# Final token chunk of the MoE combine: PE accumulation narrowed to the last two token tiles, a fourth count level in the expert-tile list, and the tail stores, fetches and adds rearranged

A Trainium2 kernel in raw Bass, reviewed for correctness before it was run.

## The reference

~~~python
import numpy as np
import jax
import jax.numpy as jnp
def _softmax(x, axis=-1):
    return jax.nn.softmax(x, axis=axis)
def _gelu(x):
    return jax.nn.gelu(x, approximate=True)
def _silu(x):
    return jax.nn.silu(x)
def _sigmoid(x):
    return jax.nn.sigmoid(x)
def _layernorm(x, axis=-1, eps=1e-05):
    m = jnp.mean(x, axis=axis, keepdims=True)
    v = jnp.var(x, axis=axis, keepdims=True)
    return (x - m) / jnp.sqrt(v + eps)
def _scatter_add(tgt, idx, src, axis=0):
    return tgt.at[idx].add(src)
def _segment_sum(src, seg, n):
    return jax.ops.segment_sum(src, seg, n)
kernel_name = 'mk_seq_preln_d1_jaxref_r8_c82277'
def setup_inputs(seed: int=0):
    np.random.seed(seed)
    _w = jnp.asarray
    def _L0_attn_setup():
        import jax, jax.numpy as jnp
        import numpy as np
        D_ATT_IN = 128
        NUM_HEADS = 16
        D_Q = 64
        D_V = 64
        D_MODEL = 128
        def _trunc_normal(key, shape, std):
            return jax.random.truncated_normal(key, -3.0, 3.0, shape, dtype=jnp.float32) * std
        key = jax.random.key(seed)
        k_x, k_q, k_k, k_v, k_o = jax.random.split(key, 5)
        def init_w(k, out_f, in_f):
            s = np.sqrt(2.0 / (in_f + out_f))
            return _trunc_normal(k, (out_f, in_f), s)
        return {'in_features': jax.random.normal(k_x, (4, 256, D_ATT_IN), dtype=jnp.float32), 'w_q': init_w(k_q, NUM_HEADS * D_Q, D_ATT_IN), 'w_k': init_w(k_k, NUM_HEADS * D_Q, D_ATT_IN), 'w_v': init_w(k_v, NUM_HEADS * D_V, D_ATT_IN), 'w_o': init_w(k_o, D_MODEL, NUM_HEADS * D_V)}
    _L0_attn_in = _L0_attn_setup()
    def _L0_ffn_setup():
        import jax, jax.numpy as jnp
        import numpy as np
        E, K, D, H = (8, 2, 128, 256)
        B, S = (1, 128)
        def _grouped_swiglu(x_sorted, counts, w1, w2, w3):
            if hasattr(jax.lax, 'ragged_dot'):
                gs = counts.astype(jnp.int32)
                h = jax.nn.silu(jax.lax.ragged_dot(x_sorted, w1, gs)) * jax.lax.ragged_dot(x_sorted, w3, gs)
                return jax.lax.ragged_dot(h, w2, gs)
            pos = jnp.arange(x_sorted.shape[0])
            eid = jnp.searchsorted(jnp.cumsum(counts), pos, side='right')
            out = jnp.zeros((x_sorted.shape[0], w2.shape[-1]), x_sorted.dtype)
            for e in range(w1.shape[0]):
                xm = jnp.where((eid == e)[:, None], x_sorted, 0.0)
                he = jax.nn.silu(xm @ w1[e]) * (xm @ w3[e])
                out = out + he @ w2[e]
            return out
        key = jax.random.key(seed)
        k0, k1, k2, k3, k4 = jax.random.split(key, 5)
        sD = 1.0 / np.sqrt(D)
        sH = 1.0 / np.sqrt(H)
        return {'hidden_states': jax.random.normal(k0, (B, S, D), jnp.float32), 'gate_w': jax.random.normal(k1, (E, D), jnp.float32) * sD, 'w1': jax.random.normal(k2, (E, D, H), jnp.float32) * sD, 'w2': jax.random.normal(k3, (E, H, D), jnp.float32) * sH, 'w3': jax.random.normal(k4, (E, D, H), jnp.float32) * sD}
    _L0_ffn_in = _L0_ffn_setup()
    _d = {'L0_attn_in_features': _L0_attn_in['in_features'], 'L0_attn_w_q': _L0_attn_in['w_q'], 'L0_attn_w_k': _L0_attn_in['w_k'], 'L0_attn_w_v': _L0_attn_in['w_v'], 'L0_attn_w_o': _L0_attn_in['w_o'], 'L0_ffn_gate_w': _L0_ffn_in['gate_w'], 'L0_ffn_w1': _L0_ffn_in['w1'], 'L0_ffn_w2': _L0_ffn_in['w2'], 'L0_ffn_w3': _L0_ffn_in['w3']}
    _x0 = _d['L0_attn_in_features']
    _d['L0_attn_in_features'] = jax.random.normal(jax.random.fold_in(jax.random.key(seed), 1), (4, 1024, 128), dtype=_x0.dtype)
    del _x0
    return _d
def reference(L0_attn_in_features, L0_attn_w_q, L0_attn_w_k, L0_attn_w_v, L0_attn_w_o, L0_ffn_gate_w, L0_ffn_w1, L0_ffn_w2, L0_ffn_w3):
    def _L0_attn_ref(in_features, w_q, w_k, w_v, w_o):
        import jax, jax.numpy as jnp
        import numpy as np
        D_ATT_IN = 128
        NUM_HEADS = 16
        D_Q = 64
        D_V = 64
        D_MODEL = 128
        def _trunc_normal(key, shape, std):
            return jax.random.truncated_normal(key, -3.0, 3.0, shape, dtype=jnp.float32) * std
        q = jnp.einsum('oi,bsi->bso', w_q, in_features)
        k = jnp.einsum('oi,bsi->bso', w_k, in_features)
        v = jnp.einsum('oi,bsi->bso', w_v, in_features)
        s = in_features.shape[-2]
        scores = jnp.einsum('bqd,bkd->bqk', q, k) / jnp.sqrt(jnp.asarray(k.shape[-1], q.dtype))
        causal = jnp.tril(jnp.ones((s, s), dtype=bool))
        scores = jnp.where(causal[None, :, :], scores, -jnp.inf)
        att = jax.nn.softmax(scores, axis=-1)
        ctx = jnp.einsum('bqk,bkd->bqd', att, v)
        return jnp.einsum('oi,bsi->bso', w_o, ctx)
    def _L0_ffn_ref(hidden_states, gate_w, w1, w2, w3):
        import jax, jax.numpy as jnp
        import numpy as np
        E, K, D, H = (8, 2, 128, 256)
        B, S = (1, 128)
        def _grouped_swiglu(x_sorted, counts, w1, w2, w3):
            if hasattr(jax.lax, 'ragged_dot'):
                gs = counts.astype(jnp.int32)
                h = jax.nn.silu(jax.lax.ragged_dot(x_sorted, w1, gs)) * jax.lax.ragged_dot(x_sorted, w3, gs)
                return jax.lax.ragged_dot(h, w2, gs)
            pos = jnp.arange(x_sorted.shape[0])
            eid = jnp.searchsorted(jnp.cumsum(counts), pos, side='right')
            out = jnp.zeros((x_sorted.shape[0], w2.shape[-1]), x_sorted.dtype)
            for e in range(w1.shape[0]):
                xm = jnp.where((eid == e)[:, None], x_sorted, 0.0)
                he = jax.nn.silu(xm @ w1[e]) * (xm @ w3[e])
                out = out + he @ w2[e]
            return out
        x = hidden_states.reshape(-1, D)
        N = x.shape[0]
        scores = jax.nn.softmax(x @ gate_w.T, axis=-1)
        top_scores, sel = jax.lax.top_k(scores, K)
        sel_flat = sel.T.reshape(-1)
        scores_flat = top_scores.T.reshape(-1)
        order = jnp.argsort(sel_flat, stable=True)
        tok_sorted = order % N
        scores_sorted = scores_flat[order]
        counts = jnp.bincount(sel_flat, length=E)
        x_sorted = x[tok_sorted]
        y = _grouped_swiglu(x_sorted, counts, w1, w2, w3)
        weighted = y * scores_sorted[:, None]
        out = jnp.zeros((N, D), x.dtype).at[tok_sorted].add(weighted)
        return out.reshape(hidden_states.shape)
    x = L0_attn_in_features
    x = x + _L0_attn_ref(_layernorm(x, axis=-1), L0_attn_w_q, L0_attn_w_k, L0_attn_w_v, L0_attn_w_o)
    x = x + _L0_ffn_ref(_layernorm(x, axis=-1), L0_ffn_gate_w, L0_ffn_w1, L0_ffn_w2, L0_ffn_w3)
    return x
_drawn_inputs = setup_inputs
def setup_inputs(seed=0):
    import zlib
    import numpy as np
    out = dict(_drawn_inputs(seed))
    spreads = {}
    factors = {}
    for name, (base, spread) in spreads.items():
        noise = np.random.default_rng([zlib.crc32(name.encode()), seed]).standard_normal(out[name].shape)
        drawn = base * np.exp(spread * noise) if base else spread * noise
        out[name] = jnp.asarray(drawn.astype(out[name].dtype))
    for name, factor in factors.items():
        out[name] = (out[name] * factor).astype(out[name].dtype)
    return out
~~~

## The kernel before

This version passed the check below.

Parts that the change does not touch are left out, as marked.

~~~python
from contextlib import ExitStack
import numpy as np
import concourse.bass as bass
from concourse import mybir
P = 128
B, S, D = 4, 1024, 128
E, H, K = 8, 256, 2
F_ATT = 1024
EPS = 1e-5
N_TOK = B * S
QT = S // P
N_TILES = B * QT
HALF_QT = QT // 2
ORDER = list(range(HALF_QT))
for _b in range(B):
    for _i in range(HALF_QT):
        late = [_b * QT + HALF_QT + _i]
        early = [(_b + 1) * QT + _i] if _b + 1 < B else []
        ORDER += late + early
assert sorted(ORDER) == list(range(N_TILES))
FC = F_ATT // P
GROUPS = [(a, 4) for a in range(0, N_TILES, 4)]
MOST = max(n for _, n in GROUPS)
NG = len(GROUPS)
ROWS_RING = 16
DMAS = (4, 5)
GROUPS_OF = {a + n: gr for gr, (a, n) in enumerate(GROUPS) for n in range(GROUPS[gr][1])}
ROW = D + 4
VG = D + E
COL_DEST, COL_W = D, D + 1
STRETCH = N_TOK + P
LANES = 8
OUT_LANES = 2 * LANES
MOST_TILES = (K * N_TOK + E * (P - 1)) // P
NT = MOST_TILES
LISTED = -(-NT // LANES) * LANES
SPARE = LISTED - K * N_TOK // P
HALF = 4
ROWS_HALF = K * P * sum(n for _, n in GROUPS[:HALF + 1])
NT0 = (ROWS_HALF - E * (P - 1)) // P // LANES * LANES
NEAR = 16
FAR, LATER = 6, 64
LEVELS = (HALF, FAR, len(GROUPS) - 1)
SEG = len(LEVELS) * E
NT1 = LISTED - NT0
assert (ROWS_HALF + E * (P - 1)) // P - NT0 <= NEAR
assert (K * P * sum(n for _, n in GROUPS[:FAR + 1]) + E * (P - 1)) // P <= LATER
N_PARTS = 5
REST_AT = [8, 9, 10, 12, 14, 16, 18]
M0 = NT0 // LANES
XS_ROWS = E * STRETCH + SPARE * P
YB_ROWS = K * N_TOK + (E + SPARE) * P
MASK = -3.0e38
IN_RANGE = "counts add up to K * N_TOK, and the expert number of a list entry is clamped to E - 1"
WIDE = H // P * D
SET = 2 * H
LIST0 = 4
RING, AHEAD = 4, 3
LEAD, LAG = 4, 3
FIN = 4
SOW_LAG = 5
BY_PE = 7
STORED = NT - BY_PE
NF = N_TILES // FIN
ZF = 4
CHUNKS = [(0, 2), (4, 4), (6, 4), (12, 4), (14, 4), (20, 4), (22, 4), (28, 2)]
N_EARLY, N_LATER = 5, 7
FETCH_AT = [66, 67, 68, 69, 70]
ADD_AT = [59, 61, 62, 64, 65]
def pieces(c):
    a, apart = CHUNKS[c]
    return [(a, FIN)] if apart == 2 and c < NF - 1 else [(a, 2), (a + apart, 2)]
assert all(sorted(ORDER[c * FIN:(c + 1) * FIN]) == [n + i for n, z in pieces(c) for i in range(z)] for c in range(NF))
XT_LEAD, TV_LEAD, S_LEAD = 3, 2, 1
STAT1_GROUP, STAT1_EARLY = 4, 12
WARM, WARM_ON = 5, 8
NORM1_LEAD, NORM1_BY_DVE = 4, 8
PV_LAG, X1_LAG, NORM2_LAG = 1, 2, 3
ROUTE_LAG, RANK_LAG, WEIGH_LAG = 2, 3, 4
def build(nc, x, w_q, w_k, w_v, w_o, gate_w, w1, w2, w3, out):
    f32, bf16 = mybir.dt.float32, mybir.dt.bfloat16
    i32, u32 = mybir.dt.int32, mybir.dt.uint32
    ALU, ACT, AX = mybir.AluOpType, mybir.ActivationFunctionType, mybir.AxisListType
    ds = bass.ds
    xs = nc.dram_tensor("expert_rows", (XS_ROWS, ROW), f32, kind="Internal").ap()
    yb = nc.dram_tensor("choice_rows", (YB_ROWS, D), f32, kind="Internal").ap()
    ctx = ExitStack()
    with ctx:
        def sb(name, shape, dt=f32):
            return ctx.enter_context(nc.sbuf_tensor(name, shape, dt))
        def pb(name):
            return ctx.enter_context(nc.psum_tensor(name, [P, 512], f32))
        def sem(name):
            return ctx.enter_context(nc.semaphore(name))
        X = sb("X", [P, N_TILES, VG])
        W = sb("W", [P, E * SET])
# ... lines 97 to 112 left out
        XX = sb("XX", [P, N_TILES, P])
        TL = sb("TL", [P, N_TILES, P + VG])
# ... lines 115 to 119 left out
        PT = sb("PT", [P, 2, S])
        woT = PT[:, 0, 0:FC * P].rearrange("p (c q) -> p c q", c=FC)
        MT = PT[:, 1, 0:P]
# ... lines 123 to 136 left out
        NL = len(LEVELS)
# ... lines 138 to 147 left out
        row0, wcol = sb("row0", [1, LISTED], i32), sb("wcol", [1, LIST0 + LISTED], i32)
        padrows = sb("padrows", [P, E + SPARE, ROW])
        xt = sb("xt", [P, LANES, ROW])
        xT = sb("xT", [P, RING, P])
        sil, g = sb("sil", [P, RING, H]), sb("g", [P, RING, H])
        ysb, ycol = sb("ysb", [P, OUT_LANES, D]), sb("ycol", [P, OUT_LANES, COL_W + 1 - COL_DEST])
        place_of_tok = sb("place_of_tok", [P, FIN, P])
        lowi, lowf = sb("lowi", [P, BY_PE], u32), sb("lowf", [P, BY_PE])
        pick = [B_[:, h, n * FIN * P:(n + 1) * FIN * P] for B_ in (Pr, PT) for h in range(2) for n in range(2)]
        yf = XX[:, 0:ZF * K * FIN, :].rearrange("p (z k i) d -> p z k i d", z=ZF, k=K)
        pS = [ctx.enter_context(nc.psum_tensor(f"scores{i}", [P, 1024], f32)) for i in range(2)]
        pT, (pM, pO) = [pb("turned0"), pb("turned1")], [pb("mixed"), pb("weighed")]
        bank = [pS[0][:, 0:512], pS[0][:, 512:], pS[1][:, 0:512], pS[1][:, 512:], *pT, pM, pO]
        x_head, x_next, x_mid, x_tail, x_far = sem("x_head"), sem("x_next"), sem("x_mid"), sem("x_tail"), sem("x_far")
        wqk_lo_in, wqk_hi_in, wv_in, wo_in, gw_in, w_in = sem("wqk_lo_in"), sem("wqk_hi_in"), sem("wv_in"), sem("wo_in"), sem("gw_in"), sem("w_in")
# ... lines 163 to 184 left out
        head_mm, step_mm, xT_rdy, sil_rdy, g_rdy = (
            sem("head_mm"), sem("step_mm"), sem("xT_rdy"), sem("sil_rdy"), sem("g_rdy"))
        ycol_rdy = sem("ycol_rdy")
        Wt_rdy, y_rdy = sem("Wt_rdy"), sem("y_rdy")
        y_zero, low_rdy, lowf_rdy, pick_rdy, sown_mm = (
            sem("y_zero"), sem("low_rdy"), sem("lowf_rdy"), sem("pick_rdy"), sem("sown_mm"))
        sum2 = sem("sum2")
        assert NF - N_EARLY == LAG
        yf_in = [sem(f"yf_in{j}") for j in range(ZF)]
        sum0, sum1, out_done = sem("sum0"), sem("sum1"), sem("out_done")
        N_DESTS = 2 + (NF - 2) // 2
        N_CONST, N_PADS, M_TILES = 6, 12 + K * N_DESTS, LISTED // LANES
        ov = out.rearrange("b (i p) d -> p (b i) d", p=P)
# ... lines 198 to 207 left out
        def group_at(s, lag):
            return next((gr for gr, (a, n) in enumerate(GROUPS) if a + n - 1 + lag == s), None)
        def wait(eng, semaphore, count):
            if count > 0:
                eng.wait_ge(semaphore, count)
        def has_xx(s):
            return is_tile(s + XT_LEAD)
# ... lines 215 to 218 left out
        def n_tl(s):
            return sum(has_tl(z) for z in range(-TV_LEAD, s + 1))
        def wide(u):
            return blocks(u) > HALF_QT
        pX = pS[1][:, 512:]
        assert not any(wide(u) and u % 2 for u in range(N_TILES - XT_LEAD))
        RANKS = pM[:, 0:(MOST + 1) * E]
        LAST_SLOT = N_TILES - 1 + LANES
        LAST_WIDE = N_TILES - HALF_QT
        assert RANK_LAG <= LANES
        assert LATER == STORED and BY_PE <= len(pick) and FIN * P == 512
        LAST = NF - 1
        yv = yb[0:K * N_TOK, :].rearrange("(k c p i) d -> p k c i d", k=K, c=NF, i=FIN)
        def projected(s):
            return pT[0] if s == 1 - TV_LEAD else pM
        def weighed(u):
            return (pO if u < N_TILES - 1 else pT[1])[:, 0:VG]
        PAIR = [0, 1, 7, 0, 1, 7, 6, 0]
        LAST_TURN = NT - LEAD
        ACC = [bank[7], bank[6]]
        def pair_bank(t):
            if t < LANES:
                return PAIR[t]
            return PAIR[LANES - RING + t % RING] if t < LAST_TURN else (t - LAST_TURN) % 2
        def pair_before(t):
            return next((n for n in range(t - 1, -1, -1) if pair_bank(n) == pair_bank(t)), None)
        assert pair_bank(LAST_TURN - 1) == 6 and pair_bank(LAST_TURN - 2) == 7 and LAST_TURN + 2 == STORED + SOW_LAG
        assert all(pair_before(t) == t - RING for t in range(LANES, LAST_TURN + 1))
        block = ctx.enter_context(nc.Block())
        @block.sync
        def _(sp):
            xv = x.rearrange("b (i p) d -> p b i d", p=P)
            Xv = X[:, :, 0:D].rearrange("p (b i) d -> p b i d", b=B)
            sp.dma_start(wo_sb, w_o).then_inc(wo_in, 16)
            H2 = HALF_QT // 2
# ... lines 254 to 272 left out
            for k in range(K):
                sp.dma_start(yv[:, k, LAST, :, :], padrows[:, 0:FIN, 0:D]).then_inc(y_zero, 16)
            def load(m, pads=(), between=False):
                _, firsts = nc.values_load_multi_w_load_instructions(
                    row0[0:1, ds(m * LANES, LANES)], engines=[sp.engine], min_val=0, max_val=XS_ROWS - P,
# ... lines 278 to 288 left out
            def rows_of(groups):
                for gr in groups:
                    sp.wait_ge(scattered[gr], 16 * K * GROUPS[gr][1])
            rows_of(range(HALF + 1))
            sp.wait_ge(list_rdy, 1)
# ... lines 294 to 304 left out
            def fetch(c):
                wait(sp, sum1, c - ZF + 1)
                for k in range(K):
                    sp.dma_start(yf[:, c % ZF, k, :, :], yv[:, k, c, :, :]).then_inc(yf_in[c % ZF], 16)
            def write(c):
                sp.wait_ge(sum1, c + 1)
                for n, z in pieces(c):
                    sp.dma_start(ov[:, n:n + z, :], X[:, n:n + z, 0:D]).then_inc(out_done, 16)
            def after_load(t):
                if t == FETCH_AT[0]:
                    for q in range(OUT_LANES):
                        sp.wait_ge(y_out[q], 16 * len(range(q, NT0 + NEAR, OUT_LANES)))
                if t in FETCH_AT:
                    fetch(FETCH_AT.index(t))
            with sp.Fori(M0, FETCH_AT[0] // LANES) as m:
                load(m)
            for m in range(FETCH_AT[0] // LANES, M_TILES):
                load(m, between=True)
            for c in range(N_EARLY):
                write(c)
            for q in range(OUT_LANES):
                sp.wait_ge(y_out[q], 16 * len(range(q, LATER, OUT_LANES)))
            for c in range(N_EARLY, NF):
                fetch(c)
            sp.wait_ge(sum2, 1)
            n, z = pieces(LAST)[0]
            sp.dma_start(ov[:, n:n + z, :], X[:, n:n + z, 0:D]).then_inc(out_done, 16)
            sp.wait_ge(out_done, 16 * sum(len(pieces(c)) for c in range(NF)))
        @block.gpsimd
        def _(pool):
            nc.gpsimd.memset(identf[:, :], 0.0).then_inc(const0, 1)
            pool.wait_ge(const0, 1)
            nc.gpsimd.affine_select(out=identf[:, :], in_=identf[:, :], compare_op=ALU.not_equal, fill=1.0,
                                    base=0, pattern=[[-1, P]], channel_multiplier=1).then_inc(ident_rdy, 1)
            nc.gpsimd.memset(halves[:, :], -0.5).then_inc(consts, 1)
            def rstd_1(u0):
                t = slice(u0, u0 + STAT1_GROUP)
                pool.wait_ge(ve1_rdy, u0 // STAT1_GROUP + 1)
                nc.gpsimd.tensor_tensor(rstd1[:, t], ve1[:, t], halves[:, :], ALU.pow).then_inc(rstd1_rdy, 1)
            def rstd_2(u):
                pool.wait_ge(ve2_rdy, u + 1)
                nc.gpsimd.tensor_tensor(rstd2[:, u:u + 1], ve2[:, u:u + 1], halves[:, 0:1],
                                        ALU.pow).then_inc(rstd2_rdy, 1)
            def pad_constants():
                nc.gpsimd.memset(padrows[:, :, :], 0.0).then_inc(const0, 1)
                pool.wait_ge(const0, 2)
                nc.gpsimd.iota(padrows[:, :, COL_DEST].bitcast(u32), [[P, E + SPARE]], base=K * N_TOK,
                               channel_multiplier=1).then_inc(pads_rdy, 1)
            def mask_constants():
                nc.gpsimd.memset(maskb[:, :], 0.0).then_inc(const0, 1)
                nc.gpsimd.memset(onesb[:, :], 1.0).then_inc(consts, 1)
                pool.wait_ge(const0, 3)
                pool.wait_ge(consts, 2)
                nc.gpsimd.affine_select(out=maskb[:, :], in_=maskb[:, :], compare_op=ALU.is_ge, fill=MASK,
                                        base=0, pattern=[[-1, P]], channel_multiplier=1).then_inc(consts, 1)
                nc.gpsimd.tensor_copy(identb[:, :], identf[:, :]).then_inc(consts, 1)
                nc.gpsimd.affine_select(out=before[:, :], in_=onesb[:, :], compare_op=ALU.is_gt, fill=0.0,
                                        base=0, pattern=[[1, P]], channel_multiplier=-1).then_inc(consts, 1)
                nc.gpsimd.memset(counted[:, 0, 0, :], 0.0).then_inc(consts, 1)
            def routing_constants():
                for k in range(K):
                    D_ = dests[:, :, k].bitcast(u32)
                    for c in (0, NF - 1):
                        n = CHUNKS[c][0]
                        nc.gpsimd.iota(D_[:, n:n + FIN], [[1, FIN]], base=k * N_TOK + c * FIN * P,
                                       channel_multiplier=FIN).then_inc(pads_rdy, 1)
                    for c in range(1, NF - 1, 2):
                        n = CHUNKS[c][0]
                        nc.gpsimd.iota(D_[:, n:n + 2 * FIN].rearrange("p (h c j) -> p h c j", h=2, c=2),
                                       [[2, 2], [FIN * P, 2], [1, 2]], base=k * N_TOK + c * FIN * P,
                                       channel_multiplier=FIN).then_inc(pads_rdy, 1)
                nc.gpsimd.iota(iota8[:, :], [[1, E]], base=0, channel_multiplier=0,
                               allow_small_or_imprecise_dtypes=True).then_inc(pads_rdy, 1)
                for to in (stretch0[:, :], stretchb[:, 0, :]):
                    nc.gpsimd.iota(to, [[STRETCH, E]], base=0, channel_multiplier=0,
                                   allow_small_or_imprecise_dtypes=True).then_inc(pads_rdy, 1)
                nc.gpsimd.iota(place_of_tok[:, :, :], [[1, FIN], [FIN, P]], base=LAST * FIN * P, channel_multiplier=0,
                               allow_small_or_imprecise_dtypes=True).then_inc(pads_rdy, 1)
                nc.gpsimd.iota(iotat[:, :], [[1, LISTED]], base=0, channel_multiplier=0,
                               allow_small_or_imprecise_dtypes=True).then_inc(pads_rdy, 1)
                nc.gpsimd.memset(zeros[:, :], 0.0).then_inc(pads_rdy, 1)
                nc.gpsimd.memset(cum[:, :], 0.0).then_inc(pads_rdy, 1)
                nc.gpsimd.memset(taken[:, :], 0.0).then_inc(pads_rdy, 1)
                nc.gpsimd.memset(base[:, :], 0.0).then_inc(pads_rdy, 1)
                nc.gpsimd.memset(wcol[:, 0:LIST0].bitcast(f32), 0.0).then_inc(pads_rdy, 1)
                nc.gpsimd.memset(rows[:, :, :, D:ROW], 0.0).then_inc(pads_rdy, 1)
            def scatter(gr, u, k):
                if (u, k) == (GROUPS[gr][0], 0):
                    pool.wait_ge(row_rdy, gr + 1)
                nc.gpsimd.indirect_dma_start(
                    xs, bass.IndirectOffsetOnAxis(ap=slots[:, u, k:k + 1], axis=0),
                    rows[:, u % ROWS_RING, k, :], None).then_inc(scattered[gr], 16)
            def store(r, q):
                pool.wait_ge(y_rdy, r * OUT_LANES + q + 1)
                if not isinstance(r, int):
                    pool.sem_inc(held, 1)
                    pool.wait_ge(step_mm, r * OUT_LANES + q + 2 + LAG)
                    pool.sem_inc(held, 1)
                nc.gpsimd.indirect_dma_start(
                    yb, bass.IndirectOffsetOnAxis(ap=ycol[:, q, 0:1].bitcast(u32), axis=0),
                    ysb[:, q, :], None).then_inc(y_out[q], 16)
            waiting = []
            pad_constants()
# ... lines 408 to 415 left out
            for s in range(N_TILES):
                u = s + STAT1_EARLY
                if is_tile(u) and u % STAT1_GROUP == STAT1_GROUP - 1:
                    rstd_1(u - STAT1_GROUP + 1)
                if waiting and (not wide(s) or s >= LAST_WIDE):
                    pool.wait_ge(xx_ev, n_xx(s))
                    scatter(*waiting.pop(0))
# ... lines 423 to 426 left out
                if waiting:
                    pool.wait_ge(pt_ev, chunks(s + 1))
                    scatter(*waiting.pop(0))
                if waiting and is_tile(s + 1) and not wide(s):
                    pool.wait_ge(p_rdy, s + 2)
                    scatter(*waiting.pop(0))
# ... lines 433 to 435 left out
            def after_tile(n):
                pool.wait_ge(step_mm, 1 + DMAS[0] * n // DMAS[1])
            turn = len(waiting)
            await_rows(NG - 1)
            for n in range(turn):
                after_tile(n)
                scatter(*waiting.pop(0))
            stored = 0
            for n in range(turn, turn + len(waiting) + NT0):
                after_tile(n)
                if (n - turn) % 5 in (0, 2) and waiting:
                    scatter(*waiting.pop(0))
                elif stored < NT0:
                    if stored == 0:
                        pool.wait_ge(y_zero, 16 * K)
                    store(stored // OUT_LANES, stored % OUT_LANES)
                    stored += 1
            with pool.Fori(NT0 // OUT_LANES, (NT - 1) // OUT_LANES) as r:
                for q in range(OUT_LANES):
                    store(r, q)
        @block.tensor
        def _(pe):
            mm = nc.tensor.matmul
            def transposes(s):
                wait(pe, xx_ev, n_xx(s - 1))
                u = s + XT_LEAD
                pe.wait_ge(xn_rdy, u + 1)
                nc.tensor.transpose(pX[:, 0:P], xn[:, u % 4, :], identf[:, :]).then_inc(xx_mm, 1)
            def scores(u):
# ... lines 465 to 468 left out
                for c in range(0, w, 512):
                    n = min(512, w - c) // P
                    keys = XX[:, k0 + c // P:k0 + c // P + n, :]
                    mm(pS[u % 2][:, c:c + n * P], TL[:, token_tile(u), 0:P], keys, start=True, stop=c + 512 < w)
                mm(pS[u % 2][:, w - P:w], identb[:, :], maskb[:, :], start=False, stop=True).then_inc(s_mm, 1)
            def projections(s):
                pe.wait_ge(xx_ev, n_xx(s + TV_LEAD - XT_LEAD))
                if s > 1 - TV_LEAD:
                    wait(pe, xg_rdy, n_tl(s - 1) if s > 2 - TV_LEAD else 1)
                gr = group_at(s - 1, RANK_LAG)
                if gr is not None:
# ... lines 480 to 482 left out
                mm(b[:, 0:P], A_sb[:, :], XX[:, n, :], start=True, stop=True)
                mm(b[:, P:P + VG + E], XX[:, n, :], M_sb[:, :], start=True, stop=True).then_inc(tl_mm, 1)
            def turn(u):
                pe.wait_ge(p_rdy, u + 1)
# ... lines 487 to 495 left out
            def ranks(gr):
# ... lines 497 to 500 left out
                wait(pe, seen_rdy, gr)
                pe.wait_ge(xg_rdy, n_tl(a + n - 1 + RANK_LAG))
                R_ = RANKS[:, 0:n * E].rearrange("p (a e) -> p a e", a=n)
                if gr in LEVELS:
                    pe.wait_ge(seen_rdy, gr + 1)
                    mm(RANKS[:, n * E:(n + 1) * E], onesb[:, :], counted[:, gr + 1, 0, :], start=True, stop=True)
                mm(R_, onesb[0:1, :], stretchb[:, 0:1, :].to_broadcast([1, n, E]), start=True, stop=False)
                mm(R_, onesb[:, :], counted[:, gr, 0:1, :].to_broadcast([P, n, E]), start=False, stop=False)
                for b in range(n - 1):
                    mm(R_[:, b + 1:, :], onesb[:, :], counted[:, gr, 1 + b:2 + b, :].to_broadcast([P, n - 1 - b, E]),
                       start=False, stop=False)
                mm(R_, before[:, :], counted[:, gr, 1:1 + n, :], start=False, stop=True).then_inc(rank_mm, 1)
            def weigh(u):
                pe.wait_ge(pt_ev, chunks(u + 1))
                if u < N_TILES - 1:
                    wait(pe, x1_rdy, u)
                for kt in range(blocks(u)):
                    i = mm(weighed(u), PT[:, u % 2, kt * P:(kt + 1) * P], TL[:, first_key(u) + kt, P:],
                           start=kt == 0, stop=kt == blocks(u) - 1)
                i.then_inc(pv_mm, 1)
            def clear():
                pe.wait_ge(y_rdy, LAST_TURN - LAG)
                for a in ACC:
                    mm(a[:, 0:2 * D], onesb[:, :], counted[:, 0, 0:1, :].to_broadcast([P, 2 * D // E, E]),
                       start=True, stop=False)
            def sow(t):
                n = t - STORED
                pe.wait_ge(y_rdy, t + 1)
                pe.wait_ge(pick_rdy, n + 1)
                for i in range(FIN):
                    o = mm(ACC[i // 2][:, i % 2 * D:(i % 2 + 1) * D], pick[n][:, i * P:(i + 1) * P], ysb[:, t % OUT_LANES, :],
                           start=False, stop=n == BY_PE - 1 and i % 2 == 1)
                    if n == BY_PE - 1 and i % 2 == 1:
                        o.then_inc(sown_mm, 1)
            pe.wait_ge(ident_rdy, 1)
            for _ in range(WARM):
                mm(pM[:, 0:P], identf[:, :], identf[:, :], start=True, stop=True)
            pe.wait_ge(gwc_rdy, 1)
            nc.tensor.transpose(pO[:, 0:E], gwc[:, :], identf[0:E, 0:E]).then_inc(gwT_mm, 1)
            pe.wait_ge(wo_in, 16)
# ... lines 541 to 563 left out
            pe.wait_ge(MT_rdy, 1)
            mm(pO[:, 0:E], MT, M_sb[:, VG:], start=True, stop=True).then_inc(MG_mm, 1)
            transposes(1 - XT_LEAD)
            pe.wait_ge(A_rdy, 1)
# ... lines 568 to 583 left out
            def pair(m, j, w):
# ... lines 585 to 587 left out
                if static and used is None:
                    pe.wait_ge(*((xT_rdy, 2 * t + 2) if t < 2 else (x1_rdy, N_TILES - 1) if b is pO else (place_rdy, NG)))
                elif static and used < LAG:
                    pe.wait_ge(xT_rdy, used + LEAD + 1)
                else:
                    pe.wait_ge(y_rdy, used - LAG + 1)
                if not static or t < LAST_TURN:
                    n = (j + LEAD) % LANES
                    pe.wait_ge(xt_in[n], 16 * (m + (j + LEAD) // LANES + 1))
                    i = nc.tensor.transpose(b[:, 0:P], xt[:, n, 0:D], identf[:, :])
                if not static or t >= LAG:
                    pe.wait_ge(g_rdy, t - LAG + 1)
                    for c in range(H // P):
                        i = mm(b[:, P:P + D], g[:, (j - LAG) % RING, c * P:(c + 1) * P], w2_sb[:, ds(w + c * D, D)],
# ... lines 602 to 608 left out
            def step(m, j, w):
                static, t = isinstance(m, int), m * LANES + j
                m_is_0 = static and m == 0
                up(m, j)
                if m_is_0 and has_xx(N_TILES + j):
                    transposes(N_TILES + j)
                pair(m, j, w[LIST0 + j - LAG])
                if static and t == STORED + SOW_LAG:
                    clear()
                if static and t >= STORED + SOW_LAG:
                    sow(t - SOW_LAG)
                if m_is_0 and has_tl(N_TILES + j):
                    projections(N_TILES + j)
                if m_is_0 and group_at(N_TILES + j, RANK_LAG) is not None:
                    ranks(group_at(N_TILES + j, RANK_LAG))
# ... lines 624 to 656 left out
                for j in range(LANES):
                    step(m, j, w)
            w = weights_of(M_TILES - 1)
            for j in range(NT - (M_TILES - 1) * LANES):
                step(M_TILES - 1, j, w)
            for t in range(NT - LAG, NT):
                sow(t - 2)
                pair(*divmod(t + LAG, LANES), w[LIST0 + t % LANES])
            sow(NT - 2)
            sow(NT - 1)
        @block.scalar
        def _(act):
            copy = nc.scalar.activation
            act.dma_start(gw_sb[:, :], gate_w).then_inc(gw_in, 16)
            def out_xx(s):
                act.wait_ge(xx_mm, n_xx(s))
                copy(XX[:, token_tile(s + XT_LEAD), :], pX[:, 0:P], ACT.Copy).then_inc(xx_ev, 1)
            def norm1(u):
                act.wait_ge(nmr1_rdy, (u - NORM1_BY_DVE) // STAT1_GROUP + 1)
                wait(act, xx_mm, n_xx(u - 4 - XT_LEAD) if u >= 4 else 0)
                copy(xn[:, u % 4, :], X[:, token_tile(u), 0:D], ACT.Identity, bias=nmr1[:, u:u + 1],
                     scale=rstd1[:, u:u + 1]).then_inc(xn_rdy, 1)
            def out_tl(s):
                u = s + TV_LEAD
                act.wait_ge(tl_mm, n_tl(s))
                copy(TL[:, token_tile(u), :], projected(s)[:, 0:P + VG], ACT.Copy).then_inc(tl_ev, 1)
                act.wait_ge(sd1_rdy, u // STAT1_GROUP + 1)
                copy(X[:, token_tile(u), D:], projected(s)[:, P + VG:P + VG + E], ACT.Copy, scale=sd1[:, u:u + 1]).then_inc(xg_rdy, 1)
            def out_pt(u):
                for c in range(chunks(u + 1) - chunks(u)):
                    n = chunks(u) + c
                    w = (min(4 * c + 4, blocks(u)) - 4 * c) * P
                    act.wait_ge(pt_mm, n + 1)
                    copy(PT[:, u % 2, 4 * c * P:4 * c * P + w], pT[n % 2][:, 0:w], ACT.Copy).then_inc(pt_ev, 1)
            def exps(u):
                w = blocks(u) * P
                act.wait_ge(max_rdy, u + 1)
                copy(Pr[:, u % 2, 0:w], pS[u % 2][:, 0:w], ACT.Exp, bias=negmax[:, u:u + 1], scale=1.0,
                     accum_out=rowsum[:, u:u + 1]).then_inc(p_rdy, 1)
# ... lines 696 to 709 left out
            for s in range(-XT_LEAD, LAST_SLOT + 1):
# ... lines 711 to 721 left out
                if s == -XT_LEAD:
                    act.wait_ge(woT_mm, FC)
                    copy(woT[:, FC // 2:, :].rearrange("p c q -> p (c q)"), pT[1][:, :],
                         ACT.Copy).then_inc(woT_hi_rdy, 1)
                    act.wait_ge(M_mm, 1)
                    copy(M_sb[:, 0:P], pS[1][:, 0:P], ACT.Copy).then_inc(M_rdy, 1)
                if s == 1 - TV_LEAD:
# ... lines 729 to 731 left out
                if s == -XT_LEAD:
                    act.wait_ge(MT_mm, 1)
                    copy(MT, pO[:, P:2 * P], ACT.Copy).then_inc(MT_rdy, 1)
                    act.wait_ge(A_mm, 1)
                    copy(A_sb[:, :], pS[0][:, 0:P], ACT.Copy, scale=float(F_ATT) ** -0.5).then_inc(A_rdy, 1)
                if s + NORM1_LEAD >= NORM1_BY_DVE and is_tile(s + NORM1_LEAD):
# ... lines 738 to 746 left out
            with act.Fori(1, M0 - 1) as m:
                w = weights_of(m, LANES)
                for j in range(LANES):
                    stage(m + (j + AHEAD) // LANES, (j + AHEAD) % LANES, w[j])
                    silu(m, j)
            act.wait_ge(list_rdy, 2)
            with act.Fori(M0 - 1, M_TILES - 1) as m:
                w = weights_of(m, LANES)
# ... lines 755 to 757 left out
            w = weights_of(M_TILES - 1, LANES - AHEAD)
            last = NT - (M_TILES - 1) * LANES
            for j in range(last):
                if j + AHEAD < last:
                    stage(M_TILES - 1, j + AHEAD, w[j])
                silu(M_TILES - 1, j)
            for c in range(N_EARLY, N_LATER):
                act.wait_ge(sum1, c + 1)
                for n, z in pieces(c):
                    act.dma_start(ov[:, n:n + z, :], X[:, n:n + z, 0:D]).then_inc(out_done, 16)
            act.wait_ge(sum2, 2)
            n, z = pieces(LAST)[1]
            act.dma_start(ov[:, n:n + z, :], X[:, n:n + z, 0:D]).then_inc(out_done, 16)
        @block.vector
        def _(dve):
            v = nc.vector
            def stats1(u):
                v.bn_stats(bn1[:, u, :], X[:, token_tile(u), 0:D]).then_inc(bn1_rdy, 1)
            def aggregate1(u):
                dve.wait_ge(bn1_rdy, u + 1)
                v.bn_aggr(mv1[:, u, :], bn1[:, u, :]).then_inc(mv1_rdy, 1)
            def variance1(u0):
                t = slice(u0, u0 + STAT1_GROUP)
                dve.wait_ge(mv1_rdy, u0 + STAT1_GROUP)
                v.tensor_scalar(ve1[:, t], mv1[:, t, 1], EPS, None, ALU.add).then_inc(ve1_rdy, 1)
            def norm1(u):
                dve.wait_ge(rstd1_rdy, u // STAT1_GROUP + 1)
                wait(dve, xx_mm, n_xx(u - 4 - XT_LEAD) if u >= 4 else 0)
                v.tensor_scalar(xn[:, u % 4, :], X[:, token_tile(u), 0:D], mv1[:, u, 0:1], rstd1[:, u:u + 1],
                                ALU.subtract, ALU.mult).then_inc(xn_rdy, 1)
# ... lines 788 to 796 left out
            def maximum(u):
                dve.wait_ge(s_mm, u + 1)
                v.tensor_reduce(negmax[:, u:u + 1], pS[u % 2][:, 0:blocks(u) * P], AX.X, ALU.max,
                                negate=True).then_inc(max_rdy, 1)
            def inverses(u):
                dve.wait_ge(p_rdy, u + 2)
# ... lines 803 to 818 left out
            def norm2(u):
                dve.wait_ge(rstd2_rdy, u + 1)
                gr = GROUPS_OF.get(u - ROWS_RING)
                if gr is not None and u - ROWS_RING == GROUPS[gr][0]:
                    dve.wait_ge(scattered[gr], 16 * K * GROUPS[gr][1])
                v.tensor_scalar(rows[:, u % ROWS_RING, :, 0:D],
                                X[:, token_tile(u):token_tile(u) + 1, 0:D].to_broadcast([P, K, D]),
# ... lines 826 to 832 left out
            def route(gr):
# ... lines 834 to 841 left out
                dve.wait_ge(hot_rdy, gr + 1)
                v.tensor_tensor(counted[:, gr, 1:1 + n, :], hot[:, t, 0, :], hot[:, t, 1, :], ALU.add).then_inc(chosen_rdy, 1)
                wait(dve, seen_rdy, gr)
                dve.wait_ge(chosen_rdy, gr + 1)
                with nc.allow_low_precision("counts of at most 64"):
                    v.tensor_reduce(counted[:, gr + 1, 0, :], counted[:, gr, 0:1 + n, :].rearrange("p a e -> p e a"), AX.X,
                                    ALU.add).then_inc(seen_rdy, 1)
            def spread(gr):
                a, n = GROUPS[gr]
# ... lines 851 to 853 left out
                v.tensor_tensor(dlog[:, t, :], dtop[:, t, :], rstd2[:, t].unsqueeze(2).to_broadcast([P, n, 8]),
                                ALU.mult).then_inc(dlog_rdy, 1)
            def places(gr):
                a, n = GROUPS[gr]
                dve.wait_ge(rank_mm, gr + 1)
                if gr in LEVELS:
                    link(v.tensor_copy(cnt[:, LEVELS.index(gr), :], RANKS[0:1, n * E:(n + 1) * E]))
                v.tensor_tensor(picked[:, gr % 2, 0:n, :, :], hot[:, a:a + n, :, :],
                                RANKS[:, 0:n * E].rearrange("p (a e) -> p a e", a=n).unsqueeze(2).to_broadcast([P, n, K, E]),
                                ALU.mult).then_inc(place_rdy, 1)
            def place_rows(gr):
                a, n = GROUPS[gr]
                t = slice(a, a + n)
# ... lines 867 to 874 left out
            def weigh_rows(gr):
# ... lines 876 to 878 left out
                dve.wait_ge(elog_rdy, gr + 1)
                v.tensor_reduce(esum[:, t], elog[:, t, :], AX.X, ALU.add).then_inc(esum_rdy, 1)
                dve.wait_ge(esum_rdy, gr + 1)
                v.reciprocal(einv[:, t], esum[:, t]).then_inc(einv_rdy, 1)
# ... lines 883 to 885 left out
            n_link = [0]
            def link(i):
                n_link[0] += 1
                i.then_inc(listing, 1)
# ... lines 890 to 1118 left out
            pairs = X[:, :, 0:D].rearrange("p (n t) d -> p n t d", t=2)
            def add_choice(c, k):
                a, apart = CHUNKS[c]
                Xc = pairs[:, a // 2:a // 2 + apart // 2 + 1:apart // 2, :, :]
                if k == 0:
                    dve.wait_ge(yf_in[c % ZF], 16 * K * (c // ZF + 1))
                else:
                    dve.wait_ge(sum0, c + 1)
                v.tensor_tensor(Xc, Xc, yf[:, c % ZF, k, :, :].rearrange("p (n t) d -> p n t d", t=2),
                                ALU.add).then_inc([sum0, sum1][k], 1)
            for t in range(LANES, OUT_LANES + LAG):
                tile_step(0, t)
# ... lines 1131 to 1139 left out
                        add_choice(ADD_AT.index(t - k), k)
                if t == NT - LEAD - 1:
                    low_places()
                for n in range(2):
                    if STORED <= STORED + 2 * (t - NT + LEAD) + n < NT:
                        picks(STORED + 2 * (t - NT + LEAD) + n)
            for t in range(NT - LAG, NT):
                out_pair(*divmod(t + LAG, OUT_LANES))
                if t == NT - LAG:
                    for k in range(K):
                        add_choice(N_EARLY, k)
            for c in range(N_EARLY + 1, NF):
                for k in range(K):
                    add_choice(c, k)
            for h, (n, z) in enumerate(pieces(LAST)):
                dve.wait_ge(sum1, NF)
                dve.wait_ge(sown_mm, h + 1)
                v.tensor_tensor(X[:, n:n + z, 0:D], X[:, n:n + z, 0:D],
                                ACC[h][:, 0:z * D].rearrange("p (n d) -> p n d", d=D),
                                ALU.add).then_inc(sum2, 1)
_INS = ["L0_attn_in_features", "L0_attn_w_q", "L0_attn_w_k", "L0_attn_w_v", "L0_attn_w_o",
        "L0_ffn_gate_w", "L0_ffn_w1", "L0_ffn_w2", "L0_ffn_w3"]
_OUT = (B, S, D)
def kernel(**inputs):
    import concourse.bacc as bacc
    from concourse.bass_utils import run_bass_kernel_spmd
    nc = bacc.Bacc("TRN2", target_bir_lowering=False, num_devices=1)
    arrays, args = {}, []
    for name in _INS:
        a = np.ascontiguousarray(inputs[name])
        arrays[name] = a
        args.append(nc.dram_tensor(name, a.shape, mybir.dt.from_np(a.dtype), kind="ExternalInput").ap())
    out = nc.dram_tensor("out", _OUT, mybir.dt.float32, kind="ExternalOutput").ap()
# ... lines 1173 to 1176 left out
~~~

## The change

The change makes the one-hot PE combine cheaper by restricting it to the last `SOWN = 2` token tiles. A fourth count level covers all tokens except those two tiles, so every row of the other tiles falls in the first `STORED = 67` list tiles and goes through DRAM. Only four list tiles are then summed by matmul, in one PSUM bank that a start flag opens in place of a separate clearing matmul. The last chunk's two choice halves are fetched on the SP and ACT queues and added after the PE sum, so its fetch overlaps the remaining work.

~~~diff
--- before.py
+++ after.py
@@ -38,14 +38,16 @@
 HALF = 4
 ROWS_HALF = K * P * sum(n for _, n in GROUPS[:HALF + 1])
 NT0 = (ROWS_HALF - E * (P - 1)) // P // LANES * LANES
 NEAR = 16
-FAR, LATER = 6, 64
-LEVELS = (HALF, FAR, len(GROUPS) - 1)
+FAR, LATER = 6, 63
+SOWN = 2
+LEVELS = (HALF, FAR, len(GROUPS) - 1, len(GROUPS) - 1)
 SEG = len(LEVELS) * E
 NT1 = LISTED - NT0
 assert (ROWS_HALF + E * (P - 1)) // P - NT0 <= NEAR
 assert (K * P * sum(n for _, n in GROUPS[:FAR + 1]) + E * (P - 1)) // P <= LATER
+assert GROUPS[-1][1] > SOWN
 N_PARTS = 5
 REST_AT = [8, 9, 10, 12, 14, 16, 18]
 M0 = NT0 // LANES
 XS_ROWS = E * STRETCH + SPARE * P
@@ -58,16 +60,17 @@
 RING, AHEAD = 4, 3
 LEAD, LAG = 4, 3
 FIN = 4
 SOW_LAG = 5
-BY_PE = 7
-STORED = NT - BY_PE
+STORED = (K * P * (N_TILES - SOWN) + E * (P - 1)) // P
+BY_PE = NT - STORED
 NF = N_TILES // FIN
 ZF = 4
 CHUNKS = [(0, 2), (4, 4), (6, 4), (12, 4), (14, 4), (20, 4), (22, 4), (28, 2)]
 N_EARLY, N_LATER = 5, 7
 FETCH_AT = [66, 67, 68, 69, 70]
 ADD_AT = [59, 61, 62, 64, 65]
+REST_OF = (STORED // OUT_LANES, STORED % OUT_LANES)
 def pieces(c):
     a, apart = CHUNKS[c]
     return [(a, FIN)] if apart == 2 and c < NF - 1 else [(a, 2), (a + apart, 2)]
 assert all(sorted(ORDER[c * FIN:(c + 1) * FIN]) == [n + i for n, z in pieces(c) for i in range(z)] for c in range(NF))
@@ -150,11 +153,11 @@
         xt = sb("xt", [P, LANES, ROW])
         xT = sb("xT", [P, RING, P])
         sil, g = sb("sil", [P, RING, H]), sb("g", [P, RING, H])
         ysb, ycol = sb("ysb", [P, OUT_LANES, D]), sb("ycol", [P, OUT_LANES, COL_W + 1 - COL_DEST])
-        place_of_tok = sb("place_of_tok", [P, FIN, P])
+        place_of_tok = sb("place_of_tok", [P, SOWN, P])
         lowi, lowf = sb("lowi", [P, BY_PE], u32), sb("lowf", [P, BY_PE])
-        pick = [B_[:, h, n * FIN * P:(n + 1) * FIN * P] for B_ in (Pr, PT) for h in range(2) for n in range(2)]
+        pick = [B_[:, h, n * SOWN * P:(n + 1) * SOWN * P] for B_ in (Pr, PT) for h in range(2) for n in range(2)]
         yf = XX[:, 0:ZF * K * FIN, :].rearrange("p (z k i) d -> p z k i d", z=ZF, k=K)
         pS = [ctx.enter_context(nc.psum_tensor(f"scores{i}", [P, 1024], f32)) for i in range(2)]
         pT, (pM, pO) = [pb("turned0"), pb("turned1")], [pb("mixed"), pb("weighed")]
         bank = [pS[0][:, 0:512], pS[0][:, 512:], pS[1][:, 0:512], pS[1][:, 512:], *pT, pM, pO]
@@ -187,9 +190,9 @@
         ycol_rdy = sem("ycol_rdy")
         Wt_rdy, y_rdy = sem("Wt_rdy"), sem("y_rdy")
         y_zero, low_rdy, lowf_rdy, pick_rdy, sown_mm = (
             sem("y_zero"), sem("low_rdy"), sem("lowf_rdy"), sem("pick_rdy"), sem("sown_mm"))
-        sum2 = sem("sum2")
+        sum2, last0, last1 = sem("sum2"), sem("last0"), sem("last1")
         assert NF - N_EARLY == LAG
         yf_in = [sem(f"yf_in{j}") for j in range(ZF)]
         sum0, sum1, out_done = sem("sum0"), sem("sum1"), sem("out_done")
         N_DESTS = 2 + (NF - 2) // 2
@@ -221,13 +224,13 @@
         def wide(u):
             return blocks(u) > HALF_QT
         pX = pS[1][:, 512:]
         assert not any(wide(u) and u % 2 for u in range(N_TILES - XT_LEAD))
-        RANKS = pM[:, 0:(MOST + 1) * E]
+        RANKS = pM[:, 0:(MOST + 2) * E]
         LAST_SLOT = N_TILES - 1 + LANES
         LAST_WIDE = N_TILES - HALF_QT
         assert RANK_LAG <= LANES
-        assert LATER == STORED and BY_PE <= len(pick) and FIN * P == 512
+        assert BY_PE <= len(pick) and STORED // OUT_LANES == (NT - 1) // OUT_LANES
         LAST = NF - 1
         yv = yb[0:K * N_TOK, :].rearrange("(k c p i) d -> p k c i d", k=K, c=NF, i=FIN)
         def projected(s):
             return pT[0] if s == 1 - TV_LEAD else pM
@@ -235,16 +238,29 @@
             return (pO if u < N_TILES - 1 else pT[1])[:, 0:VG]
         PAIR = [0, 1, 7, 0, 1, 7, 6, 0]
         LAST_TURN = NT - LEAD
         ACC = [bank[7], bank[6]]
+        def sown_at(i):
+            return (ACC[0], 0) if i < SOWN - 2 else (ACC[1], (i - SOWN + 2) * D)
         def pair_bank(t):
             if t < LANES:
                 return PAIR[t]
             return PAIR[LANES - RING + t % RING] if t < LAST_TURN else (t - LAST_TURN) % 2
         def pair_before(t):
             return next((n for n in range(t - 1, -1, -1) if pair_bank(n) == pair_bank(t)), None)
-        assert pair_bank(LAST_TURN - 1) == 6 and pair_bank(LAST_TURN - 2) == 7 and LAST_TURN + 2 == STORED + SOW_LAG
+        assert pair_bank(LAST_TURN - 1) == 6 and pair_bank(LAST_TURN - 2) == 7 and STORED >= LAST_TURN - LAG
         assert all(pair_before(t) == t - RING for t in range(LANES, LAST_TURN + 1))
+        def stores_in(eng, t0, t1):
+            for q in range(OUT_LANES):
+                if len(range(q, t1, OUT_LANES)) > len(range(q, t0, OUT_LANES)):
+                    eng.wait_ge(y_out[q], 16 * len(range(q, t1, OUT_LANES)))
+        def fetch_last(eng, k):
+            eng.wait_ge(sum1, LAST - ZF + 1)
+            eng.dma_start(yf[:, LAST % ZF, k, :, :], yv[:, k, LAST, :, :]).then_inc(yf_in[LAST % ZF], 16)
+        def write_last(eng, h):
+            n, z = pieces(LAST)[h]
+            eng.wait_ge(last1, h + 1)
+            eng.dma_start(ov[:, n:n + z, :], X[:, n:n + z, 0:D]).then_inc(out_done, 16)
         block = ctx.enter_context(nc.Block())
         @block.sync
         def _(sp):
             xv = x.rearrange("b (i p) d -> p b i d", p=P)
@@ -321,15 +337,14 @@
             for m in range(FETCH_AT[0] // LANES, M_TILES):
                 load(m, between=True)
             for c in range(N_EARLY):
                 write(c)
-            for q in range(OUT_LANES):
-                sp.wait_ge(y_out[q], 16 * len(range(q, LATER, OUT_LANES)))
-            for c in range(N_EARLY, NF):
+            stores_in(sp, 0, LATER)
+            for c in range(N_EARLY, LAST):
                 fetch(c)
-            sp.wait_ge(sum2, 1)
-            n, z = pieces(LAST)[0]
-            sp.dma_start(ov[:, n:n + z, :], X[:, n:n + z, 0:D]).then_inc(out_done, 16)
+            stores_in(sp, LATER, STORED)
+            fetch_last(sp, 0)
+            write_last(sp, 0)
             sp.wait_ge(out_done, 16 * sum(len(pieces(c)) for c in range(NF)))
         @block.gpsimd
         def _(pool):
             nc.gpsimd.memset(identf[:, :], 0.0).then_inc(const0, 1)
@@ -377,9 +392,9 @@
                                allow_small_or_imprecise_dtypes=True).then_inc(pads_rdy, 1)
                 for to in (stretch0[:, :], stretchb[:, 0, :]):
                     nc.gpsimd.iota(to, [[STRETCH, E]], base=0, channel_multiplier=0,
                                    allow_small_or_imprecise_dtypes=True).then_inc(pads_rdy, 1)
-                nc.gpsimd.iota(place_of_tok[:, :, :], [[1, FIN], [FIN, P]], base=LAST * FIN * P, channel_multiplier=0,
+                nc.gpsimd.iota(place_of_tok[:, :, :], [[1, SOWN], [FIN, P]], base=LAST * FIN * P + FIN - SOWN, channel_multiplier=0,
                                allow_small_or_imprecise_dtypes=True).then_inc(pads_rdy, 1)
                 nc.gpsimd.iota(iotat[:, :], [[1, LISTED]], base=0, channel_multiplier=0,
                                allow_small_or_imprecise_dtypes=True).then_inc(pads_rdy, 1)
                 nc.gpsimd.memset(zeros[:, :], 0.0).then_inc(pads_rdy, 1)
@@ -452,8 +467,10 @@
                     stored += 1
             with pool.Fori(NT0 // OUT_LANES, (NT - 1) // OUT_LANES) as r:
                 for q in range(OUT_LANES):
                     store(r, q)
+            for q in range(REST_OF[1]):
+                store(REST_OF[0], q)
         @block.tensor
         def _(pe):
             mm = nc.tensor.matmul
             def transposes(s):
@@ -503,8 +520,12 @@
                 R_ = RANKS[:, 0:n * E].rearrange("p (a e) -> p a e", a=n)
                 if gr in LEVELS:
                     pe.wait_ge(seen_rdy, gr + 1)
                     mm(RANKS[:, n * E:(n + 1) * E], onesb[:, :], counted[:, gr + 1, 0, :], start=True, stop=True)
+                if gr == NG - 1:
+                    for b in range(n - SOWN + 1):
+                        mm(RANKS[:, (n + 1) * E:(n + 2) * E], onesb[:, :], counted[:, gr, b, :], start=b == 0,
+                           stop=b == n - SOWN)
                 mm(R_, onesb[0:1, :], stretchb[:, 0:1, :].to_broadcast([1, n, E]), start=True, stop=False)
                 mm(R_, onesb[:, :], counted[:, gr, 0:1, :].to_broadcast([P, n, E]), start=False, stop=False)
                 for b in range(n - 1):
                     mm(R_[:, b + 1:, :], onesb[:, :], counted[:, gr, 1 + b:2 + b, :].to_broadcast([P, n - 1 - b, E]),
@@ -517,22 +538,18 @@
                 for kt in range(blocks(u)):
                     i = mm(weighed(u), PT[:, u % 2, kt * P:(kt + 1) * P], TL[:, first_key(u) + kt, P:],
                            start=kt == 0, stop=kt == blocks(u) - 1)
                 i.then_inc(pv_mm, 1)
-            def clear():
-                pe.wait_ge(y_rdy, LAST_TURN - LAG)
-                for a in ACC:
-                    mm(a[:, 0:2 * D], onesb[:, :], counted[:, 0, 0:1, :].to_broadcast([P, 2 * D // E, E]),
-                       start=True, stop=False)
             def sow(t):
                 n = t - STORED
                 pe.wait_ge(y_rdy, t + 1)
                 pe.wait_ge(pick_rdy, n + 1)
-                for i in range(FIN):
-                    o = mm(ACC[i // 2][:, i % 2 * D:(i % 2 + 1) * D], pick[n][:, i * P:(i + 1) * P], ysb[:, t % OUT_LANES, :],
-                           start=False, stop=n == BY_PE - 1 and i % 2 == 1)
-                    if n == BY_PE - 1 and i % 2 == 1:
-                        o.then_inc(sown_mm, 1)
+                for i in range(SOWN):
+                    a, at = sown_at(i)
+                    o = mm(a[:, at:at + D], pick[n][:, i * P:(i + 1) * P], ysb[:, t % OUT_LANES, :],
+                           start=n == 0 and at == 0, stop=n == BY_PE - 1, skip_group_check=True)
+                if n == BY_PE - 1:
+                    o.then_inc(sown_mm, 1)
             pe.wait_ge(ident_rdy, 1)
             for _ in range(WARM):
                 mm(pM[:, 0:P], identf[:, :], identf[:, :], start=True, stop=True)
             pe.wait_ge(gwc_rdy, 1)
@@ -612,10 +629,8 @@
                 up(m, j)
                 if m_is_0 and has_xx(N_TILES + j):
                     transposes(N_TILES + j)
                 pair(m, j, w[LIST0 + j - LAG])
-                if static and t == STORED + SOW_LAG:
-                    clear()
                 if static and t >= STORED + SOW_LAG:
                     sow(t - SOW_LAG)
                 if m_is_0 and has_tl(N_TILES + j):
                     projections(N_TILES + j)
@@ -659,10 +674,11 @@
             w = weights_of(M_TILES - 1)
             for j in range(NT - (M_TILES - 1) * LANES):
                 step(M_TILES - 1, j, w)
             for t in range(NT - LAG, NT):
-                sow(t - 2)
                 pair(*divmod(t + LAG, LANES), w[LIST0 + t % LANES])
+                if t - 2 >= STORED:
+                    sow(t - 2)
             sow(NT - 2)
             sow(NT - 1)
         @block.scalar
         def _(act):
@@ -760,15 +776,15 @@
             for j in range(last):
                 if j + AHEAD < last:
                     stage(M_TILES - 1, j + AHEAD, w[j])
                 silu(M_TILES - 1, j)
+            stores_in(act, 0, STORED)
+            fetch_last(act, 1)
             for c in range(N_EARLY, N_LATER):
                 act.wait_ge(sum1, c + 1)
                 for n, z in pieces(c):
                     act.dma_start(ov[:, n:n + z, :], X[:, n:n + z, 0:D]).then_inc(out_done, 16)
-            act.wait_ge(sum2, 2)
-            n, z = pieces(LAST)[1]
-            act.dma_start(ov[:, n:n + z, :], X[:, n:n + z, 0:D]).then_inc(out_done, 16)
+            write_last(act, 1)
         @block.vector
         def _(dve):
             v = nc.vector
             def stats1(u):
@@ -856,9 +872,12 @@
             def places(gr):
                 a, n = GROUPS[gr]
                 dve.wait_ge(rank_mm, gr + 1)
                 if gr in LEVELS:
-                    link(v.tensor_copy(cnt[:, LEVELS.index(gr), :], RANKS[0:1, n * E:(n + 1) * E]))
+                    link(v.tensor_copy(cnt[:, NL - 1 if gr == NG - 1 else LEVELS.index(gr), :],
+                                       RANKS[0:1, n * E:(n + 1) * E]))
+                if gr == NG - 1:
+                    link(v.tensor_copy(cnt[:, NL - 2, :], RANKS[0:1, (n + 1) * E:(n + 2) * E]))
                 v.tensor_tensor(picked[:, gr % 2, 0:n, :, :], hot[:, a:a + n, :, :],
                                 RANKS[:, 0:n * E].rearrange("p (a e) -> p a e", a=n).unsqueeze(2).to_broadcast([P, n, K, E]),
                                 ALU.mult).then_inc(place_rdy, 1)
             def place_rows(gr):
@@ -1142,22 +1161,32 @@
                     low_places()
                 for n in range(2):
                     if STORED <= STORED + 2 * (t - NT + LEAD) + n < NT:
                         picks(STORED + 2 * (t - NT + LEAD) + n)
-            for t in range(NT - LAG, NT):
-                out_pair(*divmod(t + LAG, OUT_LANES))
-                if t == NT - LAG:
-                    for k in range(K):
-                        add_choice(N_EARLY, k)
-            for c in range(N_EARLY + 1, NF):
-                for k in range(K):
-                    add_choice(c, k)
+            out_pair(*divmod(NT, OUT_LANES))
+            add_choice(N_EARLY, 0)
+            out_pair(*divmod(NT + 1, OUT_LANES))
+            add_choice(N_EARLY, 1)
+            out_pair(*divmod(NT + 2, OUT_LANES))
+            for k in range(K):
+                add_choice(N_EARLY + 1, k)
+            n1 = N_TILES - SOWN
+            dve.wait_ge(sown_mm, 1)
+            for i in range(SOWN - 2):
+                v.tensor_tensor(X[:, n1 + i, 0:D], X[:, n1 + i, 0:D], ACC[0][:, i * D:(i + 1) * D],
+                                ALU.add).then_inc(sum2, 1)
+            v.tensor_tensor(X[:, N_TILES - 2:, 0:D], X[:, N_TILES - 2:, 0:D],
+                            ACC[1][:, 0:2 * D].rearrange("p (n d) -> p n d", d=D), ALU.add).then_inc(sum2, 1)
+            dve.wait_ge(yf_in[LAST % ZF], 16 * K * (LAST // ZF + 1))
             for h, (n, z) in enumerate(pieces(LAST)):
-                dve.wait_ge(sum1, NF)
-                dve.wait_ge(sown_mm, h + 1)
-                v.tensor_tensor(X[:, n:n + z, 0:D], X[:, n:n + z, 0:D],
-                                ACC[h][:, 0:z * D].rearrange("p (n d) -> p n d", d=D),
-                                ALU.add).then_inc(sum2, 1)
+                at = n - CHUNKS[LAST][0]
+                if h == 1:
+                    dve.wait_ge(sum2, 1)
+                v.tensor_tensor(X[:, n:n + z, 0:D], X[:, n:n + z, 0:D], yf[:, LAST % ZF, 0, at:at + z, :],
+                                ALU.add).then_inc(last0, 1)
+                dve.wait_ge(last0, h + 1)
+                v.tensor_tensor(X[:, n:n + z, 0:D], X[:, n:n + z, 0:D], yf[:, LAST % ZF, 1, at:at + z, :],
+                                ALU.add).then_inc(last1, 1)
 _INS = ["L0_attn_in_features", "L0_attn_w_q", "L0_attn_w_k", "L0_attn_w_v", "L0_attn_w_o",
         "L0_ffn_gate_w", "L0_ffn_w1", "L0_ffn_w2", "L0_ffn_w3"]
 _OUT = (B, S, D)
 def kernel(**inputs):
~~~

## The check

The check is the build for the chip, then a run in the instruction-level simulator with its race detector on. The run must end, and the outputs must be finite and agree with the reference within bounds. The ways it can end:

A. it passes
B. a data race: two accesses to the same memory (SBUF, PSUM or DRAM) that nothing orders, a PSUM bank conflict among them
C. a semaphore race: a wait that different increments can meet, or an increment or clear that is not ordered with a wait and can change what the wait sees
D. deadlock or hang: instructions wait on each other for ever, whether the build finds the cycle, the simulator stops, or the run times out
E. NaN or inf turns up in an output or on the way
F. wrong values: finite, but they differ from the reference by more than the check allows
G. a read of memory that was never written or still holds another tile's data, or an access out of bounds
H. the build refuses the kernel: no space, an operand or instruction that the hardware rules do not allow, or a check of the builder such as low-precision accumulation
I. the chip stops the program with an error

## The review, before the run

Constants: `NT = 71` and `LISTED = 72`. `STORED = (256*30 + 1016)//128 = 67`, so `BY_PE = 4`, and `REST_OF = (4, 3)`. `LATER = 63` meets its assert, since 8184//128 = 63.

**List levels.** `LEVELS = (4, 6, 7, 7)`, and `LEVELS.index(7)` would give 2. `places` avoids that with `NL - 1 if gr == NG - 1`, and it puts the partial count in `cnt[:, NL - 2, :]`. The partial count sums `counted[:, 7, 0..2, :]`, which is everything through u = 29. `ORDER[28:32]` is 28..31, so this excludes exactly token tiles 30 and 31. PE waits `seen_rdy >= gr + 1` first. The new columns 40:48 lie inside the widened `RANKS`. That group closes before `R_` starts, and `rank_mm` fires on a later matmul. The hidden list code must follow `NL` and `SEG`; nothing visible contradicts this.

**Coverage.** Rows of tiles 0..29 need at most 67 list tiles. List tiles 67..70 therefore hold only rows of tiles 30 and 31, or padding. `place_of_tok` is 3584 + 2 + i + 4p, which matches `dests` for those tiles. Pad destinations reduced modulo 4096 would stay below 2048 and match nothing. Unstored `yb` rows remain zero from the `y_zero` DMAs, which Pool awaits before its first store.

**Stores.** The Pool loop runs r = 2, 3 (tiles 32..63). The new static stores cover 64, 65 and 66. `stores_in(sp, 0, 63)` waits for 64 on lanes 0..14 and 48 on lane 15. The second call adds 80 on lanes 0..2 and 64 on lane 15. ACT waits for all 67. A lane's next store needs that lane's `ysb` rewritten, which must follow its previous store, so a partial later increment cannot satisfy an earlier wait.

**Accumulator bank.** `sown_at` gives `ACC[1]` (`bank[6]`) at columns 0 and 128. Its last pair is t = 66; pairs 67..73 alternate banks 0 and 1. `sow(67)` waits `y_rdy >= 68`, after pair 66's y has left. `up(70)` has already needed that pair's transposed half. The first matmul has start=True at column 0, and the second uses start=False on columns 128:256, which hold stale data. The Trainium skill's PSUM page says a start clears the written-bits of the whole 2 KiB bank over the written quadrants, so the second matmul overwrites. No other start reaches bank 6 before the read.

**Sow count.** `STORED + SOW_LAG = 72` exceeds the last step, 70, so no sow runs inside `step`. The tail runs 67 and 68 after pairs 72 and 73, then 69 and 70. Picks are made at t = 67 and 68, two each. `sown_mm` rises once and is awaited as 1.

**Tail.** DVE's wait for chunk 5 needs stores through 62, hence `y_rdy` 63 and `step_mm` at most 68. Both are already met once `out_pair` 71 has run, so there is no cycle. `sum1` ends at 7, and no wait exceeds 7. Slot 3 of `yf` is refilled after `sum1 >= 4`. `yf_in[3]` reaches 64 only with both queues' DMAs. X tiles 30 and 31 receive the PE sum, then `sum2 >= 1`, then the two adds linked by `last0`. The writes wait for `last1` 1 and 2. `out_done` totals 15 pieces, equal to the final wait.

**Shapes.** `pick[n]` is [128, 256] and `place_of_tok` is 2 x 128. The four picks used all lie in `Pr`, which attention no longer needs. The number of `pads_rdy` increments is unchanged.

**Least trust.** The hidden `low_places` and `picks` deserve it. The first PE lane moves from 0 to 3, so an `ycol[:, 0:BY_PE]` there would take the wrong tiles, and a split by `FIN` would mismatch. `sow` indexes by `t % OUT_LANES`, and the new assert on `STORED // OUT_LANES` rules out lane wrap. That suggests a general slice. Second is the start=False half under `skip_group_check`.

Chances: A 0.74, B 0.04, C 0.02, D 0.03, E 0.01, F 0.08, G 0.02, H 0.05, I 0.01.

Forecast: A

## The result

The version passed the check. It also gave the right result on a Trainium2 chip.

## Which parts matter

Each of these was run through the same check:

- the change without its part at lines 521 to 665 (from `def clear():`) of the kernel before: was refused by the build ("IndexError: slice (Some(256), Some(384), None) for dimension 1 is out of range [0, 256] for [128, 256] /   line 1207, in kernel: build(nc, *args, out) /   line 473, in build: @block.tensor")
- the change without its part at lines 764 to 1159 (from `for c in range(N_EARLY, N_LATER):`) of the kernel before: read memory that it had not written, or went out of bounds ("RuntimeError: Attempt to read data for sbuf tensor cnt (id: 56) accessed memory that's uninitialized")

## Why

**Count levels.** `LEVELS` now ends in 7 twice, so `LEVELS.index(7)` gives 2. `places` sends the full count to `NL - 1` and the count without the last two tiles to `cnt[:, NL - 2, :]`. The second run decides this point. With the ACT and DVE edits dropped, the old copy writes row 2 only for the last group, so nothing visible writes row 3, and the run stopped with "sbuf tensor cnt (id: 56) accessed memory that's uninitialized". The left-out list code therefore reads a row that only the new copies fill. That run dropped the tail edits too, but it stopped on `cnt` and says nothing about them.

**Which rows go where.** `STORED = (K * P * (N_TILES - SOWN) + E * (P - 1)) // P` is 8696 // 128 = 67, and `BY_PE` is 4. Rows of the first 30 token tiles need at most 67 list tiles. The partial count sums `counted[:, gr, b, :]` for b = 0, 1, 2, so it leaves out u = 30 and 31, which are token tiles 30 and 31.

The two paths are disjoint. List tiles 0 to 66 are scattered to `yb`, and 67 to 70 go through PE. The `yb` rows of the last chunk that nobody stores stay zero from the `y_zero` DMAs, which Pool awaits before its first store. If the partial count took in one group tile too few, a row of tile 29 could land past list tile 66, match no pick and be lost (not run).

**Pick width.** `place_of_tok` starts at 3584 + 2, which meets `dests` for tiles 30 and 31. The first run shows that pick width and PE loop must change together. The old `sow` takes four slices from a 256-column pick, and the build refused the slice from 256 to 384.

**Accumulator bank.** Only `bank[6]` is used. Its last pair is t = 66, and later pairs alternate banks 0 and 1. `sow(67)` follows pair 72 and waits `pe.wait_ge(y_rdy, t + 1)`, that is 68, so pair 66's output for tile 63 has been evacuated. `up(70)`, earlier on PE, needed its transposed half.

`start=n == 0 and at == 0` raises the flag once. The Trainium skill's PSUM page says such a flag clears the written-bits of the whole 2 KiB bank on the written quadrants. The first matmul at column 128 therefore overwrites stale data, and later ones add. A flag on both halves of list tile 67 would also have been sound only while column 0 had nothing more to keep: the second flag clears column 0's bits, so list tile 68's matmul there would overwrite list tile 67's sum (not run).

**Last fetch and adds.** SP and ACT each fetch one choice into `yf[:, 3]` after all 67 stores have completed and `sum1 >= 4`. Both raise `yf_in[3]`, and DVE waits for 64: 32 from chunk 3 plus 32 here. X tiles 30 and 31 take the PE sum, then `dve.wait_ge(sum2, 1)`, then two adds linked by `last0`. The writes wait for `last1` 1 and 2. `out_done` totals 1 + 12 + 2 = 15 pieces.

**No cycle.** ACT's fetch needs only Pool's stores and earlier sums. SP and ACT block on `last1` after issuing their fetches.

**Not settled.** Neither run isolates the start flag, the tail semaphores or the static stores. `low_places`, `picks` and the list code are left out above; the pass vouches for them only as a whole.

## On a chip

The chip run gave the right result, so nothing is known to be left open for this version. The Trainium skill's PSUM page says written-bits belong to physical PSUM and that a misplaced start flag gives wrong numbers with no error, so a comparison with the reference is the test for the single flag on `bank[6]`. The simulator's race detector found no unordered access; nothing else shown covers timing variation between runs on the chip.

## The review in hindsight

The forecast of a pass was right. The deciding step was working the constants out (67 stored, 4 by PE) and following rows, picks and stores from them. It saw that "`LEVELS.index(7)` would give 2" and that the two new copies avoid it; the second run fails on `cnt` when those copies are dropped. It also argued the PSUM point from bank 6's last pair, t = 66, and the single start at column 0, though it kept the start=False half as its second doubt.

Its remark that the hidden list code "must follow `NL` and `SEG`" was left as an assumption, and the second run supports it. Its least-trusted place, `low_places` and `picks`, lies in left-out lines, and the pass gives no sign of a fault there. No real flaw shows.

## What to carry to other kernels

When a list of levels gains a repeated value, check every lookup by value: `index` finds only the first, and the row meant for the second can stay unwritten. When a buffer's width is cut, find every loop that slices it. When two column ranges of one PSUM bank accumulate together, check that a start flag comes only on the first matmul issued there, and that this matmul writes every quadrant that the others write, since the flag clears the written-bits of the whole bank on the quadrants written.
